# A change to a kernel

A Trainium2 kernel in raw Bass. Each change is traced through the code before it is run; then its result is given, and at the end why.

## The inputs

From the reference program:

~~~python
kernel_name = 'mk_xattn_ffn_d1_seqx_r2_b17d90'
~~~

The reference program's inputs, by name, type and shape:

~~~text
x: float32 [64, 256, 1024]
ctx_512: float32 [64, 256, 256]
L0_ffn_router_w: float32 [8, 1024]
L0_ffn_w1: float32 [8, 1408, 1024]
L0_ffn_w2: float32 [8, 1024, 704]
~~~

## The kernel

This version passes the check below. Parts that the changes do not touch are left out, as marked.

~~~python
from contextlib import ExitStack
import concourse.bass as bass
from concourse import mybir
P = 128
ALU = mybir.AluOpType
ACT = mybir.ActivationFunctionType
AX = mybir.AxisListType
F32 = mybir.dt.float32
F16 = mybir.dt.float16
I32 = mybir.dt.int32
U32 = mybir.dt.uint32
RMAX = bass.bass_isa.ReduceOp.max
EPS = 1e-5
EXPONENT = 0x7F800000
KV = 8
G = 4
D = 32
BLOCK = 512
# ... lines 19 to 21 left out
def at_least(eng, sem, value):
    if not isinstance(value, int) or value > 0:
        eng.wait_ge(sem, value)
def settle(eng, passed):
    eng.sem_inc(passed, 1)
def prepare_weights(nc, w1, w2, router_w, w1_parts, w2_parts, scales, slots_init, router_parts, router_scale,
                    ident, tokens):
    E, F2, H = w1.shape
    I = F2 // 2
    FT = F2 // P
    HT = H // P
    FULL = I // P
    HALF = I - FULL * P
# ... lines 35 to 42 left out
    with ExitStack() as ctx:
# ... lines 44 to 71 left out
        r_bank = ctx.enter_context(nc.psum_tensor("r_bank", [P, HT, E], F32))
        w_loaded = [sem("w_loaded0"), sem("w_loaded1")]
        tiles_maxed = sem("w_tiles_maxed")
        maxed = sem("w_maxed")
# ... lines 76 to 112 left out
        def _(sp):
# ... lines 114 to 127 left out
            def store(e, par):
                sp.wait_ge(scaled, e + 1)
                sp.dma_start(scales[bass.ds(e * P, P), :], sc[:, :]).then_inc(scales_stored, 16)
                for c in range(CH):
                    sp.wait_ge(low, e * GROUPS + (2 * c + 2))
                    to = w1_parts[bass.ds(e * (FT * P) + c * P, P), :] if c < FT else \
                        w2_parts[bass.ds(e * (IT * P) + (c - FT) * P, P), :]
                    sp.dma_start(to, parts[:, c % SLOTS, :]).then_inc(stored[c % SLOTS], 16)
# ... lines 136 to 151 left out
        def _(pe):
            pe.wait_ge(r_loaded, 16)
            for t in range(HT):
                last = pe.transpose(r_bank[:, t, :], r_in[:, t * P:(t + 1) * P], ident[0:E, 0:E])
            last.then_inc(r_transposed, 1)
            def transposes(e, par):
                wait_loaded(pe, e, par)
                for c in range(CH):
                    for half in range(2):
                        g = 2 * c + half
                        at_least(pe, low, e * GROUPS + (g - BANKS + 1))
                        for q in range(4):
                            t = half * 4 + q
                            src = w1_in[:, par, c, t * P:(t + 1) * P] if c < FT else \
                                w2_in[:, par, t, (c - FT) * P:(c - FT + 1) * P]
                            last = pe.transpose(bank(par, g)[:, q, :], src, ident[:, :])
                        last.then_inc(transposed, 1)
            over_experts(pe, transposes)
        @block.scalar
        def _(act):
            def highs(e, par):
                act.wait_ge(scaled, e + 1)
                for c in range(CH):
                    s = c % SLOTS
                    at_least(act, stored[s], e * (16 * USES[s]) + 16 * (c // SLOTS))
                    for half in range(2):
                        g = 2 * c + half
                        act.wait_ge(transposed, e * GROUPS + (g + 1))
                        act.activation(dest(c, half, 0), bank(par, g), ACT.Copy,
# ... lines 181 to 183 left out
        def _(pool):
# ... lines 185 to 188 left out
            def over_partitions(e, par):
                pool.wait_ge(maxed, e + 1)
# ... lines 191 to 195 left out
        def _(dve):
# ... lines 197 to 217 left out
            def expert(e, par):
# ... lines 219 to 225 left out
                dve.reduce_max(part_max[:, 1:2], tile_max[:, FT:FT + HT], AX.X).then_inc(maxed, 1)
# ... lines 227 to 286 left out
def fuse(nc, x, ctx_in, x1, xn_parts, slots, w1_parts, w2_parts, scales, router_parts, router_scale, ident,
         ident16, strict, ones16, expert_order, tok, next_slot, taken, capacity):
    B, S, H = x.shape
    C = ctx_in.shape[2]
    E = expert_order.shape[2]
    HT = H // P
    NH = KV * G
    FT = w1_parts.shape[0] // (E * P)
    IT = w2_parts.shape[0] // (E * P)
    FULL = IT - 1
    HALF = P // 2
    TT = BLOCK // P
    GR = 2 * TT
    assert S == 2 * P and C == KV * D and H == NH * D and HT == 8 and FT == 2 * FULL + 1
# ... lines 301 to 309 left out
    RING = 4
# ... lines 311 to 313 left out
    with ExitStack() as ctx:
# ... lines 315 to 322 left out
        qsrc = sb("a_qsrc", [P, 2, 2, NH, 2 * D], F16)
        ksrc = sb("a_ksrc", [P, 2, KV, P], F16)
        QS = sb("a_qs", [P, KV, G * S], F16)
        KS = sb("a_ks", [P, 2, KV, S], F16)
        V1 = sb("a_v", [P, 2, 2, KV, 2 * D + 2], F16)
        PF = sb("a_p", [P, 4, 2 * S], F32)
        PH = sb("a_ph", [P, 2, 2, 2, 2 * S], F16)
        PL = sb("a_pl", [P, 2, 2, 2, 2 * S], F16)
        att = sb("a_att", [P, 2, G, D], F32)
# ... lines 332 to 352 left out
        both = sb("a_both", [P, 2, E], F16)
# ... lines 354 to 356 left out
        where = sb("a_where", [P, 2, 2], F32)
        slot_ix = sb("a_slot_ix", [P, 2, 2], U32)
        entry = sb("a_entry", [P, 2, 2, 2], U32)
        entry_f = entry[:, :, :, :].rearrange("p a b c -> p (a b c)").bitcast(F32)\
            .rearrange("p (a b c) -> p a b c", a=2, b=2)
        w1r = sb("e_w1", [P, RING, HT, 2, P], F16)
        w2b = sb("e_w2", [P, IT, 2, H], F16)
        xg = sb("e_xg", [P, 2, 2 * H], F16)
        xT = sb("e_xt", [P, 2, HT, BLOCK], F16)
        th = sb("e_th", [P, 2, BLOCK], F32)
        yT = sb("e_yt", [P, 2, IT, BLOCK], F16)
        rows = sb("e_rows", [P, 2, H], F32)
        idx = sb("e_idx", [P, 2, TT, 2], U32)
        scl = sb("e_scl", [P, 2, 4], F32)
        gate = sb("e_gate", [P, TT], F32)
        blk = sb("e_blk", [P, 2, 2], I32)
        left, best, lead = sb("e_left", [P, E], F32), sb("e_best", [P, 1], F32), sb("e_lead", [P, E], F32)
        lpri, top, one = sb("e_lpri", [P, E], F32), sb("e_top", [P, 1], F32), sb("e_one", [P, E], F32)
        at, spot = sb("e_at", [P, E], F32), sb("e_spot", [P, 1], F32)
        TR = ps("a_tr", [P, HT, P], F16)
        MX = ps("a_mx", [P, 2, 2, S], F32)
        SC = ps("a_sc", [P, 2 * S], F32)
        PV = ps("a_pv", [P, 2, G, 2 * D], F32)
        MI = ps("a_mi", [P, 512], F32)
        LG = MI[:, 256:256 + 2 * E].rearrange("p (c e) -> p c e", c=2)
        CN = MI[:, 320:320 + 3 * E].rearrange("p (c e) -> p c e", c=3)
        CS = MI[:, 352:353]
        Y = ps("e_y", [P, 2, BLOCK], F32)
        scattered = sem("scattered")
        rows_out = [sem("e_rows_out0"), sem("e_rows_out1")]
        xg_in = [sem("e_xg_in0"), sem("e_xg_in1")]
        x_in = sem("x_in")
        ctx_got = [sem("ctx_in0"), sem("ctx_in1")]
        xres_in = [sem("xres_in0"), sem("xres_in1")]
        passed, sp_passed, dve_passed = sem("a_passed"), sem("a_sp_passed"), sem("a_dve_passed")
        filled = sem("a_filled")
        rows_cleared = sem("a_rows_cleared")
        xg_cleared, blanked = sem("e_xg_cleared"), sem("e_blanked")
# ... lines 395 to 401 stand in the diff
                     "x2_turned", "x2_there", "logits", "route", "edged", "counts",
                     "x1_stored"):
            n[name] = sem("a_" + name)
        p_low2 = sem("a_p_low2")
        newt = [sem("a_newton1"), sem("a_newton2")]
        xn_stored = sem("xn_stored")
        max_in = [sem("max_in0"), sem("max_in1")]
        picked = sem("e_picked")
        idx_in = [sem("e_idx_in0"), sem("e_idx_in1")]
        scl_in = [sem("e_scl_in0"), sem("e_scl_in1")]
        w1_in = [sem(f"e_w1_in{s}") for s in range(RING)]
        w2_in = [sem(f"e_w2_in{m}") for m in range(IT)]
        turned, x_there = sem("e_turned"), sem("e_x_there")
        y1_there, y2_there = sem("e_y1_there"), sem("e_y2_there")
        tanh_done, up5_done = sem("e_tanh_done"), sem("e_up5_done")
        gt_done, prod_done = sem("e_gt_done"), sem("e_prod_done")
        high, low = sem("e_high"), sem("e_low")
        gates, weighed = sem("e_gates"), sem("e_weighed")
        block = ctx.enter_context(nc.Block())
        def over_steps(eng, body):
            for i in range(LEAD):
                body(i, i % 2, False)
            with eng.Fori(LEAD // 2, (LAG - 1) // 2) as r:
                body(r * 2, 0, False)
                body(r * 2 + 1, 1, False)
            for i in range(LAG - 1, LAG + 1):
                body(i, i % 2, True)
            with eng.Fori((LAG + 1) // 2, B // 2 - 1) as r:
                body(r * 2, 0, True)
                body(r * 2 + 1, 1, True)
            for i in range(B - 2, B + TAIL):
                body(i, i % 2, True)
        def on(b):
            return not isinstance(b, int) or 0 <= b < B
        def live(m, fused):
            return 0 <= m < MAIN if isinstance(m, int) else fused
        def mx(i, k):
            return (i - 1, k - 1) if k >= 1 else (i - 2, 7)
# ... lines 440 to 447 left out
        def piece(at_):
            return range(WORK * at_ // POS, WORK * (at_ + 1) // POS)
        def y1_ends(at_):
            return [f // (3 * HT) for f in piece(at_) if f < UPS and f % (3 * HT) == 3 * HT - 1]
        def y2_ends(at_):
            return [(f - UPS) // ROW for f in piece(at_) if f >= UPS and (f - UPS) % ROW == ROW - 1]
        def turns(at_):
            return [(f - UPS) // ROW for f in piece(at_) if f >= UPS and (f - UPS) % ROW == 0]
# ... lines 456 to 458 left out
        def _(sp):
# ... lines 460 to 476 left out
            def max_rows(b, p):
                sp.wait_ge(n["max_low"], b * 4 + (p + 1))
                for s in range(2):
                    sp.dma_start(QS[96 + s:97 + s, 2 * p:2 * p + 2, :].rearrange("o v (g s) -> o (v g) s", g=G),
# ... lines 481 to 498 left out
            def load_slots(m, slot, e):
# ... lines 500 to 504 left out
                first = sp.value_load(blk[0:1, slot, 1:2], min_val=0, max_val=E * capacity)
                sp.dma_start(idx[:, slot, :, :], slots[bass.ds(first, BLOCK), :]
# ... lines 507 to 562 left out
        def _(pe):
            pe.wait_ge(filled, 3)
            pe.wait_ge(rows_cleared, 3)
            def values(i, k, par):
                b, kv = pvu(i, k)
                if not on(b):
                    return
                vp = (1 - par) if k >= 6 else par
                pe.wait_ge(n["p_low"], b * 16 + (2 * kv + 2))
                pe.wait_ge(p_low2, b * 16 + (2 * kv + 2))
                pe.wait_ge(n["v_made"], b * 2 + 2)
                at_least(pe, n["o_done"], b * 8 + kv)
                for c in range(2):
                    for g in range(G):
                        cols = slice((g % 2) * S + c * P, (g % 2) * S + (c + 1) * P)
                        for tt in range(2):
                            pe.matmul(PV[:, c, g, 0:D + 2], PH[:, kv % 2, g // 2, tt, cols],
                                      V1[:, vp, tt, kv, 0:D + 2], start=tt == 0, stop=False)
                            pe.matmul(PV[:, c, g, 0:D], PH[:, kv % 2, g // 2, tt, cols],
                                      V1[:, vp, tt, kv, D + 2:2 * D + 2], start=False, stop=False)
                            last = pe.matmul(PV[:, c, g, 0:D + 2], PL[:, kv % 2, g // 2, tt, cols],
                                             V1[:, vp, tt, kv, 0:D + 2], start=False, stop=tt == 1)
                last.then_inc(n["pv"], 1)
            def score(i, k, par, q):
                b, kv = scu(i, k)
                if not on(b):
                    return
                sp_ = (1 - par) if k >= 5 else par
                half, tt = q // 2, q % 2
                if q == 0:
                    pe.wait_ge(max_in[(kv // 2) % 2], b * 64 + 32 * (kv // 4 + 1))
                at_least(pe, n["exps"], b * 32 + (4 * kv + q))
                pe.matmul(SC[:, :], KS[:, sp_, kv, tt * P:(tt + 1) * P],
                          QS[:, kv, half * 2 * S:(half + 1) * 2 * S],
                          start=True, stop=True).then_inc(n["scores"], 1)
            def max_score(i, k, par, q):
                b, kv = mx(i, k)
                if not on(b):
                    return
                mp = (1 - par) if k >= 1 else par
                half, gp = q // 2, q % 2
                if q == 0:
                    pe.wait_ge(n["q_there"], b * 4 + (kv // 2 + 1))
                    pe.wait_ge(n["k_there"], b * 2 + 2)
                at_least(pe, n["maxed"], b * 32 + (4 * kv + q - 1))
                for g2 in range(2):
                    g = 2 * gp + g2
                    last = pe.matmul(MX[:, q % 2, g2, :], QS[0:96, kv, g * S + half * P:g * S + half * P + P],
                                     KS[0:96, mp, kv, :], start=True, stop=True)
                last.then_inc(n["max_scores"], 1)
            def turn_q(i, k, par, fused):
                b, j = i - 1, k // 2
                if k % 2 == 1 or not on(b):
                    return
                if j == 0:
                    pe.wait_ge(n["q_low"], b * 2 + 2)
                    pe.wait_ge(n["k_there"], b * 2 + 2)
                    if live(i - LAG, fused):
                        pe.wait_ge(x_there, (i - LAG + 1) * GR)
                elif j == 3 and live(i - LAG + 1, fused):
                    pe.wait_ge(x_there, (i - LAG + 1) * GR + 3)
                elif j < 3 and on(i - 4):
                    pe.wait_ge(n["x2_there"], (i - 4) * 4 + 2 * j)
                else:
                    pe.wait_ge(n["q_there"], b * 4 + j)
                for hp in range(4):
                    for c in range(2):
                        head = 8 * j + 2 * hp
                        last = pe.transpose(TR[:, 2 * hp + c, :],
                                            qsrc[:, 1 - par, c, head:head + 2, :].rearrange("p a b -> p (a b)"),
                                            ident16[:, :])
                last.then_inc(n["q_turned"], 1)
            def turn_x(i, k, fused):
                b, c, part = i - 4, k // 2, k % 2
                if k >= 4 or not on(b):
                    return
                if k == 0:
                    pe.wait_ge(n["x_low"], b * 2 + 2)
                if k in (0, 2) and on(i - 1):
                    pe.wait_ge(n["q_there"], (i - 1) * 4 + (k // 2 + 1))
                elif k == 0:
                    pe.wait_ge(x_there, (i - LAG + 1) * GR)
                else:
                    pe.wait_ge(n["x2_there"], b * 4 + k)
                for t in range(HT):
                    last = pe.transpose(TR[:, t, :], xhl[:, c, part * H + t * P:part * H + (t + 1) * P],
                                        ident16[:, :])
                last.then_inc(n["x2_turned"], 1)
            def turn_k(i, k, fused):
                tt = k - 6
                if tt < 0 or not on(i):
                    return
                pe.wait_ge(n["k_low"], i + 1)
                if live(i - LAG + 1, fused):
                    pe.wait_ge(x_there, (i - LAG + 1) * GR + (4 if tt == 0 else 7))
                elif tt == 1:
                    pe.wait_ge(n["k_there"], i * 2 + 1)
                elif on(i - 1):
                    pe.wait_ge(n["q_there"], (i - 1) * 4 + 4)
                for kv in range(KV):
                    last = pe.transpose(TR[:, kv, :], ksrc[:, tt, kv, :], ident16[:, :])
                last.then_inc(n["k_turned"], 1)
            def turn_rows(i, g):
                m1, c, part = i - LAG + 1, g // 2, g % 2
                pe.wait_ge(xg_in[c % 2], m1 * 32 + 16 * (c // 2 + 1))
                if g == 0 and on(i - 1):
                    pe.wait_ge(n["q_there"], (i - 1) * 4 + 3)
                elif g == 0:
                    pe.wait_ge(n["x2_there"], (i - 4) * 4 + 4)
                elif g == 3 and on(i - 1):
                    pe.wait_ge(n["q_there"], (i - 1) * 4 + 4)
                elif g in (4, 7) and on(i):
                    pe.wait_ge(n["k_there"], i * 2 + (1 if g == 4 else 2))
                else:
                    pe.wait_ge(x_there, m1 * GR + g)
                for t in range(HT):
                    last = pe.transpose(TR[:, t, :], xg[:, c % 2, part * H + t * P:part * H + (t + 1) * P],
                                        ident16[:, :])
                last.then_inc(turned, 1)
            def sum_ctx(i):
                if not on(i):
                    return
                pe.wait_ge(n["ctx_max"], i + 1)
                at_least(pe, n["max_low"], (i - 2) * 4 + 3)
                pe.matmul(CS, ones[:, :], cmax[:, :], start=True, stop=True).then_inc(n["ctx_all"], 1)
            def turn_max(i, k):
                b, p = mtu(i, k - 1)
                if k % 2 == 0 or not on(b):
                    return
                if k == 1 and on(i):
                    pe.wait_ge(n["ctx_chain"], i * 4 + 1)
                pe.wait_ge(n["maxed"], b * 32 + 8 * (p + 1))
                at_least(pe, n["max_low"], b * 4 + p)
                if k == 5 and on(i - 4):
                    pe.wait_ge(n["route"], (i - 4) * ROUTE + 1)
                if k == 7 and on(i - 4):
                    pe.wait_ge(n["route"], (i - 4) * ROUTE + COUNTS_READ)
                for c in range(2):
                    last = pe.transpose(MI[0:2 * G, c * P:(c + 1) * P], nmax[:, c, 8 * p:8 * p + 8], ident[:, :])
                last.then_inc(n["max_turned"], 1)
            def maxes_out(i, pairs):
                if on(i - 1):
                    pe.wait_ge(n["max_low"], (i - 1) * 4 + pairs)
                else:
                    pe.wait_ge(n["max_low"], 4 * B)
            def router(i, c):
                b = i - 4
                if not on(b):
                    return
                pe.wait_ge(n["x2_there"], b * 4 + (2 * c + 2))
                maxes_out(i, c)
                at_least(pe, n["route"], b * ROUTE)
                for t in range(HT):
                    for px, pr in ((0, 0), (0, 1), (1, 0)):
                        last = pe.matmul(LG[:, c, :], xT2[:, px, t, :], router_parts[:, t, pr, :],
                                         start=t == 0 and px + pr == 0, stop=t == HT - 1 and px == 1)
                last.then_inc(n["logits"], 1)
# ... lines 720 to 731 left out
            def up_product(m, mpar, f):
# ... lines 733 to 745 left out
                last = pe.matmul(Y[:, bank, :], w1r[:, t % RING, h, pw, :], xT[:, px, h, :],
                                 start=r == 0, stop=r == 3 * HT - 1)
                if r == 3 * HT - 1:
                    last.then_inc(y1_there, 1)
            def down_product(m, mpar, f):
# ... lines 751 to 764 left out
                last = pe.matmul(Y[:, bank, :], yT[:, py, t, c * P:(c + 1) * P],
                                 w2b[:, t, pw, half * (H // 2):(half + 1) * (H // 2)],
                                 start=r == 0, stop=r == ROW - 1)
                if r == ROW - 1:
                    last.then_inc(y2_there, 1)
            def experts(i, at_, par, fused):
                m = i - LAG
                for f in piece(at_):
                    if f >= UPS and (f - UPS) % ROW == 0 and live(m + 1, fused):
                        turn_rows(i, (f - UPS) // ROW)
                    if live(m, fused):
                        if f < UPS:
                            up_product(m, 1 - par, f)
                        else:
                            down_product(m, 1 - par, f)
            def iteration(i, par, fused):
                for k in range(8):
                    score(i, k, par, 0)
                    turn_q(i, k, par, fused)
                    experts(i, 8 * k, par, fused)
                    max_score(i, k, par, 0)
                    experts(i, 8 * k + 1, par, fused)
                    score(i, k, par, 1)
                    experts(i, 8 * k + 2, par, fused)
                    max_score(i, k, par, 1)
                    experts(i, 8 * k + 3, par, fused)
                    score(i, k, par, 2)
                    turn_k(i, k, fused)
                    if k in (2, 4):
                        router(i, k // 2 - 1)
                    experts(i, 8 * k + 4, par, fused)
                    max_score(i, k, par, 2)
                    turn_max(i, k)
                    if k == 0:
                        sum_ctx(i)
                    values(i, k, par)
                    experts(i, 8 * k + 5, par, fused)
                    score(i, k, par, 3)
                    turn_x(i, k, fused)
                    experts(i, 8 * k + 6, par, fused)
                    max_score(i, k, par, 3)
                    if k == 6:
                        count(i)
                    experts(i, 8 * k + 7, par, fused)
            over_steps(pe, iteration)
        @block.scalar
        def _(act):
            act.wait_ge(filled, 3)
            def exps(i, k, par, q):
                b, kv = scu(i, k)
                if not on(b):
                    return
                sp_ = (1 - par) if k >= 5 else par
                h, tt = q // 2, q % 2
                if kv == 0 and q == 0:
                    act.wait_ge(n["escaled"], b + 1)
                act.wait_ge(n["scores"], b * 32 + (4 * kv + q + 1))
                if q == 0:
                    at_least(act, n["pv"], b * 8 + (kv - 1))
                at_least(act, n["p_low"] if q < 2 else p_low2, b * 16 + (2 * kv + q % 2 - 1))
                act.activation(PF[:, q, :], SC[:, :], ACT.Exp, scale=escale[:, sp_:sp_ + 1])
                act.activation(PH[:, kv % 2, h, tt, :], SC[:, :], ACT.Exp,
                               scale=escale[:, sp_:sp_ + 1]).then_inc(n["exps"], 1)
            def x_out(i, k):
                if k < 4 and on(i - 4):
                    b, c, part = i - 4, k // 2, k % 2
                    act.wait_ge(n["x2_turned"], b * 4 + (k + 1))
                    at_least(act, n["logits"], b * 2 + c)
                    act.activation(xT2[:, part, :, :], TR[:, :, :], ACT.Copy).then_inc(n["x2_there"], 1)
            def k_out(i, k, par):
                if k >= 6 and on(i):
                    tt = k - 6
                    act.wait_ge(n["k_turned"], i * 2 + (tt + 1))
                    at_least(act, n["scores"], (i - 1) * 32)
                    act.activation(KS[0:96, par, :, tt * P:(tt + 1) * P], TR[0:96, :, :], ACT.Copy)\
                        .then_inc(n["k_there"], 1)
            def norm_x(b, c):
                if c == 0:
                    act.wait_ge(n["nbias1"], b + 1)
                act.activation(xin[:, c, :], xin[:, c, :], ACT.Identity, bias=nb1[:, c:c + 1],
                               scale=rs1[:, c:c + 1]).then_inc(n["xn_done"], 1)
            def high_q(b, par, c):
                at_least(act, n["q_turned"], (b - 1) * 4)
                act.wait_ge(n["xn_done"], b * 2 + (c + 1))
                act.activation(qsrc[:, par, c, :, 0:D], xin[:, c, :].rearrange("p (h d) -> p h d", d=D),
                               ACT.Copy).then_inc(n["q_high"], 1)
            def high_k(b, par, s):
                if s == 0:
                    act.wait_ge(n["ctx_chain"], b * 4 + 4)
                    at_least(act, n["k_turned"], b * 2)
                    at_least(act, n["v_made"], b * 2)
                for c in range(2):
                    act.activation(ksrc[:, c, :, (s + 1) * D:(s + 2) * D],
                                   cin[:, par, c, :].rearrange("p (v d) -> p v d", d=D),
                                   ACT.Copy, scale=cinv[:, 0:1]).then_inc(n["k_high"], 1)
# ... lines 860 to 865 left out
            def high_x(b, par, c):
# ... lines 867 to 869 left out
                act.activation(xhl[:, c, 0:H], xres[:, par, c, :], ACT.Copy).then_inc(n["x_high"], 1)
# ... lines 871 to 873 left out
            def bend(m, slot, mpar, o):
# ... lines 875 to 877 left out
                if o == 0:
                    act.wait_ge(scl_in[slot], (m - slot) * 8 + 16)
                    act.activation(th[0:HALF, 0, :], Y[0:HALF, mpar, :], ACT.Tanh, scale=scl[0:HALF, slot, 3:4])\
                        .then_inc(tanh_done, 1)
                    at_least(act, low, m * IT)
                    act.activation(th[0:HALF, 1, :], Y[HALF:P, mpar, :], ACT.Copy).then_inc(up5_done, 1)
                else:
                    if o == 1:
                        act.wait_ge(prod_done, m * IT + 1)
                    act.activation(th[:, o % 2, :], Y[:, (mpar + t) % 2, :], ACT.Tanh, scale=scl[:, slot, 3:4])\
                        .then_inc(tanh_done, 1)
            def high_of(m, o):
                act.wait_ge(prod_done, m * IT + (o + 1))
                if o == 0:
                    at_least(act, y2_there, m * GR)
                    act.activation(yT[0:HALF, 0, FULL, :], th[0:HALF, 0, :], ACT.Copy).then_inc(high, 1)
                else:
                    act.activation(yT[:, 0, o - 1, :], th[:, o % 2, :], ACT.Copy).then_inc(high, 1)
            def weigh(m, mpar, g):
                c, half = g // 2, g % 2
                act.wait_ge(y2_there, m * GR + (g + 1))
                if g == 0:
                    act.wait_ge(gates, m + 1)
                if half == 0:
                    at_least(act, rows_out[c % 2], m * 32 + 16 * (c // 2))
                act.activation(rows[:, c % 2, half * (H // 2):(half + 1) * (H // 2)], Y[:, (mpar + FT + g) % 2, :],
                               ACT.Copy, scale=gate[:, c:c + 1]).then_inc(weighed, 1)
            def experts(i, at_, par, fused):
                m, mpar = i - LAG, 1 - par
                if not live(m, fused):
                    return
                for t in y1_ends(at_):
                    if t % 2 == 1 or t == 0:
                        bend(m, mpar, mpar, (t + 1) // 2)
                for t in y1_ends(at_ - 1) if at_ else ():
                    if t % 2 == 0:
                        high_of(m, t // 2)
                for g in y2_ends(at_):
                    weigh(m, mpar, g)
            def iteration(i, par, fused):
                for k in range(8):
                    exps(i, k, par, 0)
                    experts(i, 8 * k, par, fused)
                    if on(i - 3) and k == 2:
                        norm_x1(i - 3, 1 - par, 0)
                    if on(i - 3) and k in (3, 4):
                        high_x(i - 3, 1 - par, k - 3)
                    if on(i) and k == 5:
                        norm_x(i, 1)
                    if on(i) and k == 6:
                        high_q(i, par, 1)
                    experts(i, 8 * k + 1, par, fused)
                    exps(i, k, par, 1)
                    experts(i, 8 * k + 2, par, fused)
                    if on(i - 3) and k == 2:
                        norm_x1(i - 3, 1 - par, 1)
                    if on(i) and k == 3:
                        high_k(i, par, 1)
                    if on(i) and k == 4:
                        norm_x(i, 0)
                    if on(i) and k == 5:
                        high_q(i, par, 0)
                    if on(i - 4) and k == 6:
                        edges(i - 4)
                    experts(i, 8 * k + 3, par, fused)
                    exps(i, k, par, 2)
                    experts(i, 8 * k + 4, par, fused)
                    k_out(i, k, par)
                    experts(i, 8 * k + 5, par, fused)
                    exps(i, k, par, 3)
                    experts(i, 8 * k + 6, par, fused)
                    x_out(i, k)
                    if on(i) and k == 1:
                        high_k(i, par, 0)
                    experts(i, 8 * k + 7, par, fused)
            over_steps(act, iteration)
        @block.gpsimd
        def _(pool):
            pool.memset(xg[:, :, :].rearrange("p a b -> p (a b)").bitcast(U32), 0).then_inc(xg_cleared, 1)
            pool.memset(ones[:, :], 1.0).then_inc(filled, 1)
            pool.memset(ksrc[:, :, :, 3 * D:3 * D + 2], 1.0).then_inc(filled, 1)
            pool.memset(ksrc[:, :, :, 3 * D + 2:P], 0.0).then_inc(filled, 1)
            def newton(sem_, b, y, w):
# ... lines 961 to 992 left out
            def attended(i, k, par):
                b, u = otu(i, k)
                if on(b):
# ... lines 996 to 999 left out
                    for c in range(2):
                        to = xres[:, bp, c, u * P:(u + 1) * P]
                        pool.tensor_tensor(to, att[:, c, :, :].rearrange("p g d -> p (g d)"), to, ALU.add)\
# ... lines 1003 to 1007 left out
            def low_q(b, par, c):
                pool.wait_ge(n["q_high"], b * 2 + (c + 1))
                pool.tensor_tensor(qsrc[:, par, c, :, D:2 * D], xin[:, c, :].rearrange("p (h d) -> p h d", d=D),
                                   qsrc[:, par, c, :, 0:D], ALU.subtract).then_inc(n["q_low"], 1)
            def copy_values(b, par):
# ... lines 1013 to 1016 left out
                for c in range(2):
                    pool.tensor_copy(V1[:, par, c, :, 0:D + 2], ksrc[:, c, :, 2 * D:3 * D + 2])
                    pool.tensor_copy(V1[:, par, c, :, D + 2:2 * D + 2], ksrc[:, c, :, 0:D])\
                        .then_inc(n["v_made"], 1)
            def low_p(i, k, q):
                b, kv = scu(i, k)
                if on(b):
                    pool.wait_ge(n["exps"], b * 32 + (4 * kv + q + 1))
                    pool.tensor_tensor(PL[:, kv % 2, q // 2, q % 2, :], PF[:, q, :],
                                       PH[:, kv % 2, q // 2, q % 2, :], ALU.subtract).then_inc(n["p_low"], 1)
# ... lines 1027 to 1077 left out
        def _(dve):
            dve.memset(QS[96:P, :, :].rearrange("p b c -> p (b c)").bitcast(F32), 0.0).then_inc(rows_cleared, 1)
# ... lines 1080 to 1082 left out
            def bc(ap, size):
                return ap.unsqueeze(2).to_broadcast([P, 2, size])
# ... lines 1085 to 1099 left out
            def choose(b, a):
                src, m = (logit, m1) if a == 0 else (logit2, m2)
# ... lines 1102 to 1105 left out
                s.then(lambda: dve.reduce_max(m[:, :], src[:, :, :], AX.X))
                s.then(lambda: dve.tensor_tensor(eq[:, :, :], src[:, :, :], bc(m[:, :], E), ALU.is_ge))
# ... lines 1108 to 1137 left out
                s.then(lambda: dve.tensor_scalar(tok[:, :], tok[:, :], float(S), None, ALU.add))
                assert s.done == ROUTE
            def pick_block(m1, slot):
                dve.wait_ge(n["route"], (m1 + 8) * ROUTE)
                at_least(dve, picked, m1 * PICK)
                at_least(dve, y1_there, (m1 - 1) * FT)
                dve.tensor_tensor(left[:, :], next_slot[:, :], taken[:, :], ALU.subtract).then_inc(picked, 1)
                dve.wait_ge(picked, m1 * PICK + 1)
                dve.reduce_max(best[:, :], left[:, :], AX.X).then_inc(picked, 1)
                dve.wait_ge(picked, m1 * PICK + 2)
                dve.tensor_scalar(lead[:, :], left[:, :], best[:, 0:1], None, ALU.is_ge).then_inc(picked, 1)
                dve.wait_ge(picked, m1 * PICK + 3)
                dve.tensor_tensor(lpri[:, :], lead[:, :], expert_order[:, 0, :], ALU.mult).then_inc(picked, 1)
                dve.wait_ge(picked, m1 * PICK + 4)
                dve.reduce_max(top[:, :], lpri[:, :], AX.X).then_inc(picked, 1)
                dve.wait_ge(picked, m1 * PICK + 5)
                dve.tensor_scalar(one[:, :], lpri[:, :], top[:, 0:1], None, ALU.is_equal).then_inc(picked, 1)
                dve.wait_ge(picked, m1 * PICK + 6)
                dve.tensor_tensor(at[:, :], one[:, :], taken[:, :], ALU.mult).then_inc(picked, 1)
                dve.wait_ge(picked, m1 * PICK + 7)
                dve.tensor_reduce(spot[:, :], at[:, :], AX.X, ALU.add).then_inc(picked, 1)
                dve.scalar_tensor_tensor(out=taken[:, :], in0=one[:, :], scalar=float(BLOCK), in1=taken[:, :],
                                         op0=ALU.mult, op1=ALU.add).then_inc(picked, 1)
                dve.tensor_scalar(blk[:, slot, 0:1], top[:, :], -1.0, float(E), ALU.mult, ALU.add).then_inc(picked, 1)
                dve.wait_ge(picked, m1 * PICK + 8)
                dve.tensor_copy(blk[:, slot, 1:2], spot[:, :]).then_inc(picked, 1)
            def max_out(i, k, q):
                b, kv = mx(i, k)
                if on(b):
                    half, gp = q // 2, q % 2
                    dve.wait_ge(n["max_scores"], b * 32 + (4 * kv + q + 1))
                    if q == 0:
                        at_least(dve, n["max_turned"], b * 4 + (kv // 2) - 3)
                    dve.reduce_max(nmax[:, half, kv * G + 2 * gp:kv * G + 2 * gp + 2], MX[:, q % 2, :, :],
                                   AX.X, negate=True).then_inc(n["maxed"], 1)
            def q_out(i, k):
                b, j = i - 1, k // 2
                if k % 2 == 0 and on(b):
# ... lines 1176 to 1188 stand in the diff
                    dve.wait_ge(n["exps"], b * 32 + (4 * kv + q + 1))
                    dve.tensor_tensor(PL[:, kv % 2, q // 2, q % 2, :], PF[:, q, :],
                                       PH[:, kv % 2, q // 2, q % 2, :], ALU.subtract).then_inc(p_low2, 1)
            def o_out(i, k, par):
                b, u = otu(i, k)
                if on(b):
                    vp = (1 - par) if k >= 7 else par
                    dve.wait_ge(n["pv"], b * 8 + (u + 1))
                    at_least(dve, n["x1_done"], b * 16 + 2 * u)
                    dve.reciprocal(orec[:, u % 2, :, :], PV[:, :, :, D]).then_inc(n["o_recip"], 1)
                    dve.wait_ge(n["o_recip"], b * 8 + (u + 1))
                    dve.wait_ge(n["vscaled"], b + 1)
                    dve.scalar_tensor_tensor(
                        out=att[:, :, :, :], in0=PV[:, :, :, 0:D], scalar=vscale[:, vp:vp + 1],
                        in1=orec[:, u % 2, :, :].unsqueeze(3).to_broadcast([P, 2, G, D]),
                        op0=ALU.mult, op1=ALU.mult).then_inc(n["o_done"], 1)
            def max_rows_out(i, k):
                b, p = mtu(i, k - 1)
                if k % 2 == 1 and on(b):
                    dve.wait_ge(n["max_turned"], b * 4 + (p + 1))
                    at_least(dve, max_in[p % 2], b * 64 + 32 * (p // 2))
                    dve.tensor_copy(mhl[:, p % 2, 0, :], MI[0:2 * G, 0:S]).then_inc(n["max_high"], 1)
                    dve.wait_ge(n["max_high"], b * 4 + (p + 1))
                    dve.tensor_tensor(mhl[:, p % 2, 1, :], MI[0:2 * G, 0:S], mhl[:, p % 2, 0, :],
                                      ALU.subtract).then_inc(n["max_low"], 1)
            def stats_x(i, c):
                if c == 0:
                    dve.wait_ge(x_in, i * 16 + 16)
                    at_least(dve, n["aggr1"], i * 2)
                for s in range(2):
                    last = dve.bn_stats(st1[:, c, s, :], xin[:, c, s * 512:(s + 1) * 512])
                last.then_inc(n["stats1"], 1)
            def spread_x(i):
                dve.wait_ge(n["stats1"], i * 2 + 2)
                at_least(dve, n["rstd1"], i * RSQRT)
                settle(dve, dve_passed)
                for c in range(2):
# ... lines 1226 to 1250 left out
            def low_k(i, par):
                dve.wait_ge(n["k_high"], i * 4 + 4)
                for c in range(2):
                    last = dve.scalar_tensor_tensor(
                        out=ksrc[:, c, :, 0:D],
                        in0=cin[:, par, c, :].rearrange("p (v d) -> p v d", d=D),
                        scalar=cinv[:, 0:1], in1=ksrc[:, c, :, D:2 * D], op0=ALU.mult, op1=ALU.subtract)
                last.then_inc(n["k_low"], 1)
            def scale_exps(i, par):
                at_least(dve, n["exps"], (i - 1) * 32)
                dve.tensor_scalar(escale[:, par:par + 1], cpow[:, :], 2.0 ** -10 / float(D) ** 0.5, None,
# ... lines 1262 to 1264 left out
            def stats_x1(b, par, c):
# ... lines 1266 to 1268 left out
                for s in range(2):
                    last = dve.bn_stats(st2[:, c, s, :], xres[:, par, c, s * 512:(s + 1) * 512])
                last.then_inc(n["stats2"], 1)
# ... lines 1272 to 1285 left out
            def rows_in(m1, g):
                c, part = g // 2, g % 2
                dve.wait_ge(turned, m1 * GR + (g + 1))
                dve.tensor_copy(xT[:, part, :, c * P:(c + 1) * P], TR[:, :, :]).then_inc(x_there, 1)
# ... lines 1290 to 1321 left out
            def experts(i, at_, par, fused):
                m, mpar = i - LAG, 1 - par
                if live(m, fused):
                    for t in y1_ends(at_):
# ... lines 1326 to 1329 left out
                    for t in y1_ends(at_ - 1) if at_ else ():
                        if t % 2 == 0:
                            low_of(m, t // 2)
                if live(m + 1, fused):
                    for g in turns(at_):
# ... lines 1335 to 1391 left out
def schedule(nc, next_slot, taken, table, size, capacity):
    E = next_slot.shape[1]
    n_most = table.shape[1]
    with ExitStack() as ctx:
# ... lines 1396 to 1399 left out
        first = sb("s_first", [P, E], F32)
# ... lines 1401 to 1418 left out
        def _(dve):
# ... lines 1420 to 1424 left out
            def lay_out(to, n, size, blocks, start):
# ... lines 1426 to 1434 left out
                step(dve.tensor_scalar(to[:, :, 0], expert[:, 0:n], float(E - 1), None, ALU.min))
                step(dve.tensor_tensor(offs[:, 0:n, :], num[:, 0:n, :], over_experts(ends[:, 0:E]), ALU.subtract))
                step(dve.tensor_scalar(offs[:, 0:n, :], offs[:, 0:n, :], float(size), None, ALU.mult))
# ... lines 1438 to 1441 left out
                step(dve.scalar_tensor_tensor(out=to[:, :, 1], in0=past[:, 0:n, E], scalar=float(E * capacity),
                                              in1=slot[:, 0:n], op0=ALU.mult, op1=ALU.add))
            dve.wait_ge(counted, 1)
            step(dve.tensor_copy(first[:, :], taken[:, :]))
            step(dve.tensor_copy(num[:, :, :].rearrange("p b e -> p (b e)"), num_i[:, :]))
            step(dve.tensor_tensor(count[:, :], next_slot[:, :], first[:, :], ALU.subtract))
            step(dve.tensor_scalar(count_i[:, :], count[:, :], float(size - 1), None, ALU.add))
            step(dve.tensor_single_scalar(blocks_i[:, :], count_i[:, :], size.bit_length() - 1,
                                          ALU.arith_shift_right))
            step(dve.tensor_copy(blocks[:, :], blocks_i[:, :]))
            lay_out(table, n_most, size, blocks, first)
def run_experts(nc, stage, size, out, xn_parts, slots, table, w1_parts, w2_parts, scales, ident16,
                tokens, experts):
    H = out.shape[1]
    HT = H // P
    FT = w1_parts.shape[0] // (experts * P)
    IT = w2_parts.shape[0] // (experts * P)
    FULL = IT - 1
    HALF = P // 2
    n_blocks = table.shape[1]
    TT = size // P
    GR = 2 * TT
    with ExitStack() as ctx:
# ... lines 1465 to 1478 left out
        xT = sb(f"{stage}_xt", [P, 2, HT, size], F16)
        silu = sb(f"{stage}_silu", [P, 2, size], F32)
        up5 = sb(f"{stage}_up5", [HALF, size], F32)
        prod = sb(f"{stage}_prod", [P, 2, size], F32)
        yT = sb(f"{stage}_yt", [P, 2, IT, size], F16)
        gate = sb(f"{stage}_gate", [P, TT], F32)
        rows = sb(f"{stage}_rows", [P, TT, H], F32)
        y1 = ps(f"{stage}_y1", [P, 4, 512], F32)[:, :, 0:size]
# ... lines 1487 to 1518 left out
        def _(sp):
            def where(i):
                e = sp.value_load(table[0:1, bass.ds(i, 1), 0:1], min_val=0, max_val=experts - 1)
                s = sp.value_load(table[0:1, bass.ds(i, 1), 1:2], min_val=0, max_val=slots.shape[0] - size)
                return e, s
            def load_slots(to, sem_, s):
                sp.dma_start(to[:, :, :], slots[bass.ds(s, size), :].rearrange("(p c) t -> p c t", p=P))\
# ... lines 1526 to 1601 left out
        def turn(pe, b, g):
# ... lines 1603 to 1605 left out
            for t in range(HT):
                last = pe.transpose(tr[:, g % 2, t, :], xg[:, c, part * H + t * P:part * H + (t + 1) * P],
                                    ident16[:, :])
            last.then_inc(turned, 1)
        @block.tensor
        def _(pe):
# ... lines 1612 to 1614 left out
            def one(i):
                pe.wait_ge(x_there, i * GR + GR)
                for j in range(FT):
# ... lines 1618 to 1622 left out
                    for t in range(HT):
                        for pw, px in ((0, 0), (0, 1), (1, 0)):
                            last = pe.matmul(y1[:, bank, :], w1b[:, j, t, pw, :], xT[:, px, t, :],
                                             start=n == 0, stop=n == 3 * HT - 1)
                            n += 1
                    last.then_inc(y1_there, 1)
                for g in range(GR):
# ... lines 1630 to 1635 left out
                    for m in range(IT):
# ... lines 1637 to 1640 left out
                        for py, pw in terms:
                            last = pe.matmul(y2[:, g % 2, :], yT[:, py, m, cols], w2b[:, m, pw, outs],
                                             start=m == 0 and py + pw == 0, stop=m == FULL and pw == 1)
                    last.then_inc(y2_there, 1)
            over_blocks(pe, one)
        @block.scalar
        def _(act):
            def high_of(i, m):
# ... lines 1649 to 1652 left out
                act.activation(yT[0:rows_of, 0, m, :], prod[0:rows_of, m % 2, :], ACT.Copy).then_inc(high, 1)
            def one(i):
                act.wait_ge(scl_in, i * 16 + 16)
                for m in range(IT):
# ... lines 1657 to 1662 left out
                    else:
                        act.activation(silu[0:HALF, m % 2, :], y1[0:HALF, bank, :], ACT.Silu,
                                       scale=scl[0:HALF, 0:1])
                        act.activation(up5[:, :], y1[HALF:P, bank, :], ACT.Copy, scale=scl[HALF:P, 1:2])\
# ... lines 1667 to 1672 left out
        def _(dve):
# ... lines 1674 to 1679 left out
            def low_of(i, m):
                dve.wait_ge(high, i * IT + (m + 1))
                if m < FULL:
                    to, part, src = yT[:, 1, m, :], yT[:, 0, m, :], prod[:, m % 2, :]
                else:
                    to, part, src = yT[HALF:P, 0, m, :], yT[0:HALF, 0, m, :], prod[0:HALF, m % 2, :]
                dve.tensor_tensor(to, src, part, ALU.subtract).then_inc(low, 1)
# ... lines 1687 to 1718 left out
def attention_and_experts(nc, x, ctx_in, router_w, w1, w2, out):
    B, S, H = x.shape
    E, F2, _ = w1.shape
    I = F2 // 2
# ... lines 1723 to 1725 left out
    size = BLOCK // 2
    n_blocks = (rest - E) // size + E
    FT, IT = F2 // P, -(-I // P)
# ... lines 1729 to 1736 left out
    with ExitStack() as ctx:
# ... lines 1738 to 1755 left out
        schedule(nc, next_slot, taken, table, size, capacity)
        run_experts(nc, "h", size, out_rows, xn_parts, slots, table, w1_parts, w2_parts, scales, ident16, T, E)
# ... lines 1758 to 1772 left out
~~~

## The check

Each version is built for the chip and then run in the instruction-level simulator with its race detector on. The run must end, and the outputs must be finite and agree with the reference within bounds. A version can fail by a data race, a semaphore race, a deadlock, NaN or inf, wrong values, a read of memory that it has not written, or a refusal by the build. The simulator fills memory that was never written with NaN and refuses most reads of bytes that still belong to an earlier tile. The race detector takes semaphore waits and drains, with what follows from them, as order. Queue order serves between TensorE's matmuls and transposes, except in the row-tile case below; on another engine it does not order a compute instruction's write after an earlier compute instruction's read, whatever the distance. It also counts as data races, when nothing orders them, two engines on one PSUM bank and 32-partition quadrant, reads included; two matmuls from different row tiles of one tiling mode into one bank and quadrant; and two Pool instructions in which different Q7 cores both read or both write the same 16 partitions, the cores being counted from each operand's start partition. A wait on an engine's compute instruction covers its earlier compute instructions. Most reads of SBUF or PSUM bytes last written under another tensor's name are refused, padding included.

## Change 1, to the kernel above

~~~diff
--- before.py
+++ after.py
@@ -395,7 +395,7 @@
         n = {}
         for name in ("stats1", "aggr1", "rstd1", "nbias1", "xn_done", "q_high", "q_low",
                      "ctx_max", "ctx_all", "ctx_chain", "k_high", "k_low", "escaled", "v_made",
-                     "q_turned", "q_there", "k_turned", "k_there", "max_scores", "maxed",
+                     "q_turned", "q_there", "q_parts", "k_turned", "k_there", "max_scores", "maxed",
                      "max_turned", "max_high", "max_low", "scores", "exps", "p_low", "pv", "vscaled",
                      "o_recip", "o_done", "x1_done",
                      "stats2", "aggr2", "rstd2", "nbias2", "xn2_done", "x_high", "x_low",
@@ -1176,13 +1176,14 @@
                     dve.wait_ge(n["q_turned"], b * 4 + (j + 1))
                     at_least(dve, n["scores"], (b - 1) * 32 + 4 * (2 * j + 2))
                     for ab in range(2):
-                        for first, size, to in ((0, 2 * D, 0), (0, D, 2 * D)):
-                            at_ = 2 * D * ab + first
-                            src = TR[at_:at_ + size, :, :].rearrange("p (vg c) s -> p vg (c s)", c=2)
-                            dst = QS[to:to + size, 2 * j:2 * j + 2, :].rearrange(
-                                "p v (g ab cs) -> p (v g) ab cs", g=2, ab=2)[:, :, ab, :]
-                            last = dve.tensor_copy(dst, src)
-                    last.then_inc(n["q_there"], 1)
+                        src = TR[2 * D * ab:2 * D * (ab + 1), :, :].rearrange("p (vg c) s -> p vg (c s)", c=2)
+                        dst = QS[0:2 * D, 2 * j:2 * j + 2, :].rearrange(
+                            "p v (g ab cs) -> p (v g) ab cs", g=2, ab=2)[:, :, ab, :]
+                        last = dve.tensor_copy(dst, src)
+                    last.then_inc(n["q_parts"], 1)
+                    dve.wait_ge(n["q_parts"], b * 4 + (j + 1))
+                    dve.tensor_copy(QS[2 * D:3 * D, 2 * j:2 * j + 2, :], QS[0:D, 2 * j:2 * j + 2, :])\
+                       .then_inc(n["q_there"], 1)
             def low_p(i, k, q):
                 b, kv = scu(i, k)
                 if on(b):
~~~

### Trace

1. Diff, hunk by hunk.
   - Hunk 1 adds the name "q_parts" to the tuple that makes `n[name] = sem("a_" + name)`, so one new semaphore, a_q_parts.
   - Hunk 2, in q_out, keeps for each ab the copy of TR (PSUM) rows 64ab..64ab+63 into QS (SBUF) rows 0..63. It drops both copies from TR into QS rows 64..95.
   - The last TR copy now increments q_parts. DVE waits for `b * 4 + (j + 1)` on it, then copies QS[0:32, 2j:2j+2, :] to QS[64:96, 2j:2j+2, :] and increments q_there.

2. Values. TR is [128, 8, 128] F16. The source view "p (vg c) s -> p vg (c s)" with c=2 gives [64, 4, 256]. The destination has G*S = 4*256 = 1024 columns per kv, split g=2, ab=2, cs=256, giving [64, 4, 256] for fixed ab. With ab=0 the columns are 0..255 and 512..767 of each kv. With ab=1 they are 256..511 and 768..1023. Together they fill all 1024 columns of both kv entries on rows 0..63.
   Before the change, rows 64..95 at the ab columns received TR[64ab:64ab+32], which is exactly what rows 0..31 receive at those columns (to=0, first=0). The third copy therefore moves the same F16 numbers to the same columns. An F16 to F16 copy keeps finite values. Same contents.

3. Is every byte read by the third copy written first? It reads rows 0..31, columns of 2j and 2j+1, 2048 elements per partition. Step 2 shows both ab trips cover all of them under the name a_qs. No byte is left unwritten, and rows 96..127 are not read.

4. Same-engine read after write. The Trainium skill, in its VectorE page, says that the flush after a DVE op does not make a following dependent read safe and that a semaphore does. The added line `dve.wait_ge(n["q_parts"], b * 4 + (j + 1))` is that semaphore, attached to the ab=1 copy by `last.then_inc(n["q_parts"], 1)`. The ab=0 copy is earlier on DVE, and a wait on an engine's compute instruction covers its earlier compute instructions. Both writes are ordered before the read.

5. Counts of q_parts. q_out acts for odd k with on(b), so k=1,3,5,7 give j=0,1,2,3.
   - First trip: i=1, b=0, k=1 makes the count 1 and the wait is 0*4+0+1 = 1. At k=7 the count is 4 and the wait is 4.
   - Middle: b=5, j=2 gives 20 earlier increments plus 3 = 23; the wait is 5*4+3 = 23.
   - Last: b=B-1, j=3 gives 4B for both.
   Only DVE increments it, once per (b, j), and DVE is its only printed waiter. No two increments can meet one wait in different ways, and the increment is already issued in front of the wait. Neither a cycle nor a semaphore race arises from it.

6. q_there still rises once per (b, j). Does it still imply that TR is free? PE's turn_q, turn_k, turn_x and turn_rows wait on q_there before writing TR. The q_there copy is issued only after q_parts has shown both TR reads complete, so reaching q_there implies both reads are done. The remaining instruction does not touch TR at all, so no PSUM bank conflict is added.

7. Does q_there still imply full QS rows for PE? max_score waits for `b * 4 + (kv // 2 + 1)` and reads QS[0:96, kv, ...]. For kv=3 this is b*4+2, the j=1 increment. That increment comes from the copy writing rows 64..95, and rows 0..63 are complete by step 6. All 96 rows are ordered before the matmul.

8. Write after read on QS against PE. For b=3, j=1 the line `at_least(dve, n["scores"], (b - 1) * 32 + 4 * (2 * j + 2))` asks for 64+16 = 80, which is the end of kv=3 in b=2, so the scores of kv 2 and 3 have been read. It stands in front of all three copies. The max_score reads are ahead too: score waits on max_in, filled by the SP DMA after max_low, which follows max_turned, then `pe.wait_ge(n["maxed"], b * 32 + 8 * (p + 1))`, whose maxima follow max_scores. The third copy writes only columns that those waits cover. For b=0 there is no earlier batch.

9. New hazard: the third copy now reads QS rows 0..31, and DVE overwrites them one batch later. Queue order alone would not serve on DVE. Is that write ordered after this read? The read completes with q_there at b*4+j+1. PE waits for it in max_score before the score matmuls of those kv, through the chain of step 8, and the next batch's DVE write waits for those scores. For b=0, j=0: q_there 1, max_score, maxed 8, max_low 1, max_in, scores 8, then the write at b=1 waits for 0+8 = 8. Closed through PE. Within one batch, different j use disjoint columns.

10. Other writers of QS. `sp.dma_start(QS[96 + s:97 + s, ...` writes rows 96 and 97, and the DVE memset covers rows 96..127. The added copy touches rows 0..31 and 64..95. Disjoint.

11. Legality. The added tensor_copy has one SBUF input starting at partition 0 and an output starting at 64, 32 partitions each, F16, step 1. It has no second SBUF input, so it is not itself the op with inputs in different quadrants that the skill's hang condition needs. Input and output do not overlap, so a 2-port mode cannot overwrite unread source. The interface shared with GpSimd costs time only.

12. Semaphore supply. The 256 of the core gain one user. The full total cannot be formed because some declarations are left out, but fuse's printed ones number roughly a hundred, and prepare_weights, schedule and run_experts open their own stacks. No printed line points near the limit. The name a_q_parts collides with none printed.

13. Weighing. No fault follows from the printed lines. The riskiest new access is the DVE read of QS[0:32] directly behind the two PSUM copies, closed by the q_parts wait; its later overwrite is closed by the scores wait. The forecast is that the version runs to the end with unchanged values and no race.

Verdict before the run: it passes the check (chance of passing: 94 in 100).

### Result

The version passed the check. It also gave the right result on a Trainium2 chip.

## Why change 1 passed

A near version failed with a data race:

~~~text
PsumBankConflict: PSUM bank conflict (core 0): Activation READ(a_tr) and the earlier DVE READ(a_tr) both use PSUM bank 0, partitions 0-31, and nothing orders them: the earlier instruction is DVE instruction #420 and engine Activation is only synchronized with DVE instructions through #417.
Prior Instruction I-28903 : DVE TensorCopy wait:S[a_q_turned]>=1 out=[dt.float16@a_qs_set:[[8192, 64], [512, 4], [1, 256]]] in=[dt.float16@a_tr_set:[[1024, 64], [1, 1024]]] 
Current Instruction I-21780 : ACT Activation wait:S[a_q_turned]>=1 out=[dt.float16@a_qs_set+524288:[[8192, 32], [512, 4], [1, 256]]] in=[dt.float16@a_tr_set:[[1024, 32], [1, 1024]], 0, 1, 0] func=ActivationFunctionType.Copy 
~~~

From that version to this one (the hunks that bear on the fault; 6 others are left out):

~~~diff
--- before.py
+++ after.py
@@ -817,15 +811,4 @@
         def _(act):
             act.wait_ge(filled, 3)
-            def q_again(i, k):
-                b, j = i - 1, k // 2
-                if k % 2 == 0 and on(b):
-                    act.wait_ge(n["q_turned"], b * 4 + (j + 1))
-                    at_least(act, n["scores"], (b - 1) * 32 + 4 * (2 * j + 2))
-                    for ab in range(2):
-                        src = TR[2 * D * ab:2 * D * ab + D, :, :].rearrange("p (vg c) s -> p vg (c s)", c=2)
-                        dst = QS[2 * D:3 * D, 2 * j:2 * j + 2, :].rearrange(
-                            "p v (g ab cs) -> p (v g) ab cs", g=2, ab=2)[:, :, ab, :]
-                        last = act.activation(dst, src, ACT.Copy)
-                    last.then_inc(n["q_there2"], 1)
             def exps(i, k, par, q):
                 b, kv = scu(i, k)
@@ -935,5 +918,4 @@
                 for k in range(8):
                     exps(i, k, par, 0)
-                    q_again(i, k)
                     experts(i, 8 * k, par, fused)
                     if on(i - 3) and k == 2:
@@ -1199,5 +1181,8 @@
                             "p v (g ab cs) -> p (v g) ab cs", g=2, ab=2)[:, :, ab, :]
                         last = dve.tensor_copy(dst, src)
-                    last.then_inc(n["q_there"], 1)
+                    last.then_inc(n["q_parts"], 1)
+                    dve.wait_ge(n["q_parts"], b * 4 + (j + 1))
+                    dve.tensor_copy(QS[2 * D:3 * D, 2 * j:2 * j + 2, :], QS[0:D, 2 * j:2 * j + 2, :])\
+                       .then_inc(n["q_there"], 1)
             def low_p(i, k, q):
                 b, kv = scu(i, k)
~~~

The added DVE copy has to be checked in two places. It reads QS rows 0..31 just after DVE wrote them, and it stands between the TR reads and the `q_there` increment that later writers of TR rely on. `dve.wait_ge(n["q_parts"], b * 4 + (j + 1))` closes the first; for the second, `q_there` sits on a later DVE compute instruction and so covers the TR reads as well. The `q_parts` increment sits on the second TR copy and covers the first, so both PSUM reads and both SBUF writes are finished before the copy starts and before `q_there` rises. The Trainium skill's VectorE page says the flush after a DVE op does not make a same-engine read after write safe, while a semaphore does.

Rows 64..95 get the same F16 values as before, because the two ab copies fill all 1024 columns per kv on rows 0..31. The next batch's overwrite waits for `scores`, which PE reaches only through `q_there`.

The near version filled rows 64..95 on ACT straight from TR. Its `q_again` waited for `q_turned` and `scores`, as DVE's q_out did, and nothing ordered the two engines. The message names that pair: Activation and DVE both reading a_tr, bank 0, partitions 0-31. The check's rule, and the skill's PSUM page, count two engines on one bank and quadrant as a conflict, reads included. The passing version takes the source from SBUF on DVE, so no second engine joins q_out's TR reads.

The trace in hindsight. The forecast was right. Steps 4 and 6 decided it: the `q_parts` wait orders the SBUF read, and `q_there`, on a later DVE copy, still means that TR is free. Step 9 closed the new write after read through PE.

Step 5 is false in "q_out acts for odd k with on(b), so k=1,3,5,7" and "At k=7 the count is 4". The code has `if k % 2 == 0 and on(b):`, so k is 0, 2, 4, 6 and the count is 4 after k=6. The values of j and all waits stay as given.

Step 12's "roughly a hundred" rested on an estimate beside left-out declarations; the successful build settles it. The chip run gave the right result.

To carry over. When one of several PSUM copies is replaced by an SBUF copy on the same engine that reads what they wrote, check that a wait on the last PSUM copy's semaphore or an explicit drain orders it, and that the outgoing increment still implies the PSUM reads are done. If the copy goes to another engine instead, check that its reads of that bank and quadrant are ordered with the first engine's.
